# Start the first expert-output gathers during the routed phase and reorder the combine phase's gathers and second layer norm

A Trainium2 kernel in raw Bass, reviewed for correctness before it was run.

## The reference

~~~python
import numpy as np
import jax
import jax.numpy as jnp
def _softmax(x, axis=-1):
    return jax.nn.softmax(x, axis=axis)
def _gelu(x):
    return jax.nn.gelu(x, approximate=True)
def _silu(x):
    return jax.nn.silu(x)
def _sigmoid(x):
    return jax.nn.sigmoid(x)
def _layernorm(x, axis=-1, eps=1e-05):
    m = jnp.mean(x, axis=axis, keepdims=True)
    v = jnp.var(x, axis=axis, keepdims=True)
    return (x - m) / jnp.sqrt(v + eps)
def _scatter_add(tgt, idx, src, axis=0):
    return tgt.at[idx].add(src)
def _segment_sum(src, seg, n):
    return jax.ops.segment_sum(src, seg, n)
kernel_name = 'mk_seq_postln_d1_jaxref_r4_9d5e8f'
def setup_inputs(seed: int=0):
    np.random.seed(seed)
    _w = jnp.asarray
    def _L0_attn_setup():
        import jax, jax.numpy as jnp
        import numpy as np
        B, S, HID = (1, 1024, 512)
        NH, D = (16, 128)
        RATIO, TOPK, WIN = (4, 8, 128)
        ROPE_DIM = D // 2
        EPS = 1e-06
        NEG = -1e+30
        def rmsnorm(x, w):
            return x * jax.lax.rsqrt(jnp.mean(x * x, axis=-1, keepdims=True) + EPS) * w
        def apply_rope(x, pos):
            half = ROPE_DIM // 2
            inv = 1.0 / 10000.0 ** (jnp.arange(half, dtype=x.dtype) * (2.0 / ROPE_DIM))
            ang = pos.astype(x.dtype)[:, None] * inv[None, :]
            cos, sin = (jnp.cos(ang), jnp.sin(ang))
            x1, x2, rest = (x[..., :half], x[..., half:ROPE_DIM], x[..., ROPE_DIM:])
            return jnp.concatenate([x1 * cos - x2 * sin, x1 * sin + x2 * cos, rest], axis=-1)
        key = jax.random.key(seed)
        ks = jax.random.split(key, 16)
        n = jax.random.normal
        s = 0.02
        return {'hidden_states': n(ks[0], (B, S, HID), jnp.float32), 'Wq': n(ks[1], (HID, NH * D)) * s, 'bq': jnp.zeros((NH * D,)), 'Wcmp': n(ks[2], (HID, 1)) * s, 'bcmp': jnp.zeros((1,)), 'Wk': n(ks[3], (HID, D)) * s, 'bk': jnp.zeros((D,)), 'Wv': n(ks[4], (HID, D)) * s, 'bv': jnp.zeros((D,)), 'Wlk': n(ks[5], (HID, NH * D)) * s, 'blk': jnp.zeros((NH * D,)), 'Wlv': n(ks[6], (HID, NH * D)) * s, 'blv': jnp.zeros((NH * D,)), 'qn_w': jnp.ones((D,)), 'kn_w': jnp.ones((D,)), 'Wo': n(ks[7], (NH * D, HID)) * s, 'bo': jnp.zeros((HID,))}
    _L0_attn_in = _L0_attn_setup()
    def _L0_ffn_setup():
        import jax, jax.numpy as jnp
        import numpy as np
        DIM = 512
        INTER = 352
        E = 16
        TOPK = 4
        G = 4
        TOPK_G = 2
        N_SHARED = 2
        ROUTE_SCALE = 1.0
        INIT_STD = 0.02
        B, S = (1, 512)
        key = jax.random.key(seed)
        ks = jax.random.split(key, 9)
        std = INIT_STD
        x = jax.random.normal(ks[0], (B, S, DIM), jnp.float32)
        gate_w = jax.random.normal(ks[1], (E, DIM), jnp.float32) * std
        expert_bias = jnp.zeros((E,), jnp.float32)
        w1 = jax.random.normal(ks[2], (E, DIM, INTER), jnp.float32) * std
        w3 = jax.random.normal(ks[3], (E, DIM, INTER), jnp.float32) * std
        w2 = jax.random.normal(ks[4], (E, INTER, DIM), jnp.float32) * std
        sh = N_SHARED * INTER
        sw1 = jax.random.normal(ks[5], (DIM, sh), jnp.float32) * std
        sw3 = jax.random.normal(ks[6], (DIM, sh), jnp.float32) * std
        sw2 = jax.random.normal(ks[7], (sh, DIM), jnp.float32) * std
        return {'x': x, 'gate_w': gate_w, 'expert_bias': expert_bias, 'w1': w1, 'w2': w2, 'w3': w3, 'sw1': sw1, 'sw2': sw2, 'sw3': sw3}
    _L0_ffn_in = _L0_ffn_setup()
    _d = {'L0_attn_hidden_states': _L0_attn_in['hidden_states'], 'L0_attn_Wq': _L0_attn_in['Wq'], 'L0_attn_bq': _L0_attn_in['bq'], 'L0_attn_Wcmp': _L0_attn_in['Wcmp'], 'L0_attn_bcmp': _L0_attn_in['bcmp'], 'L0_attn_Wk': _L0_attn_in['Wk'], 'L0_attn_bk': _L0_attn_in['bk'], 'L0_attn_Wv': _L0_attn_in['Wv'], 'L0_attn_bv': _L0_attn_in['bv'], 'L0_attn_Wlk': _L0_attn_in['Wlk'], 'L0_attn_blk': _L0_attn_in['blk'], 'L0_attn_Wlv': _L0_attn_in['Wlv'], 'L0_attn_blv': _L0_attn_in['blv'], 'L0_attn_qn_w': _L0_attn_in['qn_w'], 'L0_attn_kn_w': _L0_attn_in['kn_w'], 'L0_attn_Wo': _L0_attn_in['Wo'], 'L0_attn_bo': _L0_attn_in['bo'], 'L0_ffn_gate_w': _L0_ffn_in['gate_w'], 'L0_ffn_expert_bias': _L0_ffn_in['expert_bias'], 'L0_ffn_w1': _L0_ffn_in['w1'], 'L0_ffn_w2': _L0_ffn_in['w2'], 'L0_ffn_w3': _L0_ffn_in['w3'], 'L0_ffn_sw1': _L0_ffn_in['sw1'], 'L0_ffn_sw2': _L0_ffn_in['sw2'], 'L0_ffn_sw3': _L0_ffn_in['sw3']}
    _x0 = _d['L0_attn_hidden_states']
    _d['L0_attn_hidden_states'] = jax.random.normal(jax.random.fold_in(jax.random.key(seed), 1), (1, 2048, 512), dtype=_x0.dtype)
    del _x0
    return _d
def reference(L0_attn_hidden_states, L0_attn_Wq, L0_attn_bq, L0_attn_Wcmp, L0_attn_bcmp, L0_attn_Wk, L0_attn_bk, L0_attn_Wv, L0_attn_bv, L0_attn_Wlk, L0_attn_blk, L0_attn_Wlv, L0_attn_blv, L0_attn_qn_w, L0_attn_kn_w, L0_attn_Wo, L0_attn_bo, L0_ffn_gate_w, L0_ffn_expert_bias, L0_ffn_w1, L0_ffn_w2, L0_ffn_w3, L0_ffn_sw1, L0_ffn_sw2, L0_ffn_sw3):
    def _L0_attn_ref(hidden_states, Wq, bq, Wcmp, bcmp, Wk, bk, Wv, bv, Wlk, blk, Wlv, blv, qn_w, kn_w, Wo, bo):
        import jax, jax.numpy as jnp
        import numpy as np
        B, S, HID = (1, 1024, 512)
        NH, D = (16, 128)
        RATIO, TOPK, WIN = (4, 8, 128)
        ROPE_DIM = D // 2
        EPS = 1e-06
        NEG = -1e+30
        def rmsnorm(x, w):
            return x * jax.lax.rsqrt(jnp.mean(x * x, axis=-1, keepdims=True) + EPS) * w
        def apply_rope(x, pos):
            half = ROPE_DIM // 2
            inv = 1.0 / 10000.0 ** (jnp.arange(half, dtype=x.dtype) * (2.0 / ROPE_DIM))
            ang = pos.astype(x.dtype)[:, None] * inv[None, :]
            cos, sin = (jnp.cos(ang), jnp.sin(ang))
            x1, x2, rest = (x[..., :half], x[..., half:ROPE_DIM], x[..., ROPE_DIM:])
            return jnp.concatenate([x1 * cos - x2 * sin, x1 * sin + x2 * cos, rest], axis=-1)
        Bq, Sq, _ = hidden_states.shape
        C = Sq // RATIO
        scale = 1.0 / jnp.sqrt(jnp.float32(D))
        pos = jnp.arange(Sq)
        q = (hidden_states @ Wq + bq).reshape(Bq, Sq, NH, D).transpose(0, 2, 1, 3)
        q = apply_rope(rmsnorm(q, qn_w), pos)
        w_log = (hidden_states @ Wcmp + bcmp).reshape(Bq, C, RATIO)
        w_cmp = jax.nn.softmax(w_log, axis=-1)
        entries = jnp.einsum('bcr,bcrh->bch', w_cmp, hidden_states.reshape(Bq, C, RATIO, HID))
        block_ends = jnp.arange(1, C + 1) * RATIO - 1
        ck = apply_rope(rmsnorm(entries @ Wk + bk, kn_w), block_ends)
        cv = entries @ Wv + bv
        sc = jnp.einsum('bhsd,bcd->bhsc', q, ck) * scale
        causal = block_ends[None, None, None, :] <= pos[None, None, :, None]
        sc = jnp.where(causal, sc, NEG)
        tv, ti = jax.lax.top_k(sc, TOPK)
        sel = (tv > NEG / 2).astype(sc.dtype)
        m = jnp.max(tv, axis=-1, keepdims=True)
        e = jnp.exp(tv - m) * sel
        pw = e / jnp.maximum(e.sum(axis=-1, keepdims=True), 1e-09)
        v_g = cv[jnp.arange(Bq)[:, None, None, None], ti]
        ctx_sparse = jnp.einsum('bhsk,bhskd->bhsd', pw, v_g)
        lk = apply_rope(rmsnorm((hidden_states @ Wlk + blk).reshape(Bq, Sq, NH, D).transpose(0, 2, 1, 3), kn_w), pos)
        lv = (hidden_states @ Wlv + blv).reshape(Bq, Sq, NH, D).transpose(0, 2, 1, 3)
        nc = Sq // WIN
        qc = q.reshape(Bq, NH, nc, WIN, D)
        def windowize(x):
            prev = jnp.pad(x, ((0, 0), (0, 0), (WIN, 0), (0, 0)))[:, :, :-WIN].reshape(Bq, NH, nc, WIN, D)
            cur = x.reshape(Bq, NH, nc, WIN, D)
            return jnp.concatenate([prev, cur], axis=3)
        kw, vw = (windowize(lk), windowize(lv))
        i = jnp.arange(WIN)[:, None]
        j = jnp.arange(2 * WIN)[None, :]
        rel = i + WIN - j
        band = (rel >= 0) & (rel <= WIN)
        kpos_ok = jnp.arange(nc)[:, None, None] * WIN - WIN + j[None] >= 0
        mask = band[None] & kpos_ok
        sl = jnp.einsum('bhcqd,bhckd->bhcqk', qc, kw) * scale
        sl = jnp.where(mask[None, None], sl, NEG)
        pl = jax.nn.softmax(sl, axis=-1)
        ctx_local = jnp.einsum('bhcqk,bhckd->bhcqd', pl, vw).reshape(Bq, NH, Sq, D)
        merged = (ctx_sparse + ctx_local) * 0.5
        out = merged.transpose(0, 2, 1, 3).reshape(Bq, Sq, NH * D) @ Wo + bo
        return out
    def _L0_ffn_ref(x, gate_w, expert_bias, w1, w2, w3, sw1, sw2, sw3):
        import jax, jax.numpy as jnp
        import numpy as np
        DIM = 512
        INTER = 352
        E = 16
        TOPK = 4
        G = 4
        TOPK_G = 2
        N_SHARED = 2
        ROUTE_SCALE = 1.0
        INIT_STD = 0.02
        B, S = (1, 512)
        b, s, d = x.shape
        T = b * s
        xf = x.reshape(T, d)
        scores = jax.nn.sigmoid(xf @ gate_w.T)
        original_scores = scores
        scores = scores + expert_bias
        sg = scores.reshape(T, G, E // G)
        group_scores = sg.max(axis=-1)
        _, gidx = jax.lax.top_k(group_scores, TOPK_G)
        gmask = jnp.zeros((T, G), bool).at[jnp.arange(T)[:, None], gidx].set(True)
        masked = jnp.where(gmask[:, :, None], sg, -jnp.inf).reshape(T, E)
        _, idx = jax.lax.top_k(masked, TOPK)
        w = jnp.take_along_axis(original_scores, idx, axis=1)
        w = w / jnp.sum(w, axis=-1, keepdims=True)
        w = w * ROUTE_SCALE
        cw = jnp.zeros((T, E), x.dtype).at[jnp.arange(T)[:, None], idx].add(w)
        h = jax.nn.silu(jnp.einsum('td,edh->teh', xf, w1)) * jnp.einsum('td,edh->teh', xf, w3)
        y = jnp.einsum('teh,ehd,te->td', h, w2, cw)
        z = jax.nn.silu(xf @ sw1) * (xf @ sw3) @ sw2
        return (y + z).reshape(b, s, d)
    x = L0_attn_hidden_states
    x = _layernorm(x + _L0_attn_ref(x, L0_attn_Wq, L0_attn_bq, L0_attn_Wcmp, L0_attn_bcmp, L0_attn_Wk, L0_attn_bk, L0_attn_Wv, L0_attn_bv, L0_attn_Wlk, L0_attn_blk, L0_attn_Wlv, L0_attn_blv, L0_attn_qn_w, L0_attn_kn_w, L0_attn_Wo, L0_attn_bo), axis=-1)
    x = _layernorm(x + _L0_ffn_ref(x, L0_ffn_gate_w, L0_ffn_expert_bias, L0_ffn_w1, L0_ffn_w2, L0_ffn_w3, L0_ffn_sw1, L0_ffn_sw2, L0_ffn_sw3), axis=-1)
    return x
_drawn_inputs = setup_inputs
def setup_inputs(seed=0):
    import zlib
    import numpy as np
    out = dict(_drawn_inputs(seed))
    spreads = {'L0_attn_bq': (0.0, 0.372),
     'L0_attn_bk': (0.0, 0.375),
     'L0_attn_bv': (0.0, 0.1),
     'L0_attn_blk': (0.0, 0.8),
     'L0_attn_blv': (0.0, 0.1),
     'L0_attn_qn_w': (1.0, 0.6),
     'L0_attn_kn_w': (1.0, 0.6),
     'L0_attn_bo': (0.0, 0.1),
     'L0_ffn_expert_bias': (0.0, 0.416)}
    factors = {'L0_ffn_gate_w': 3.775, 'L0_ffn_w1': 2.803, 'L0_ffn_w2': 2.745, 'L0_ffn_w3': 2.745}
    for name, (base, spread) in spreads.items():
        noise = np.random.default_rng([zlib.crc32(name.encode()), seed]).standard_normal(out[name].shape)
        drawn = base * np.exp(spread * noise) if base else spread * noise
        out[name] = jnp.asarray(drawn.astype(out[name].dtype))
    for name, factor in factors.items():
        out[name] = (out[name] * factor).astype(out[name].dtype)
    return out
~~~

## The kernel before

This version passed the check below.

Parts that the change does not touch are left out, as marked.

~~~python
from contextlib import ExitStack
import numpy as np
import concourse.bass as bass
from concourse import mybir
F32 = mybir.dt.float32
F32R = mybir.dt.float32r
BF16 = mybir.dt.bfloat16
I32 = mybir.dt.int32
U32 = mybir.dt.uint32
ALU = mybir.AluOpType
ACT = mybir.ActivationFunctionType
AX = mybir.AxisListType
P = 128
S = 2048
HID = 512
KC = HID // P
NH = 16
D = 128
NT = S // P
RATIO = 4
C = S // RATIO
CB = C // P
EPT = P // RATIO
TOPK = 8
ROT = D // 4
CH = 512
NCH = S // CH
TPC = CH // P
EPS = 1e-6
LN_EPS = 1e-5
NEG = -1e30
FLOOR = -1e29
TAKEN = 3e38
INTER = 352
HB = 3
E = 16
NSH = 2
EG = 4
G = E // EG
PICK = 4
PICK_G = 2
MAXT = PICK * NT + E + 2
EARLY = NCH - 1
RING = 4
QUARTERS = 4
WCOLS = 2 * KC * INTER + HB * HID
HEAD_COLS = 3 * KC * D + 2 + D
ROW = HID + E
BATCHES = ([(k, c) for k in range(3) for c in range(EARLY)]
           + [(3, 0), (0, 3), (3, 1), (1, 3), (3, 2), (2, 3), (3, 3)])
AHEAD = 0
def hb_rows(b):
    return min(P, INTER - b * P)
def wait_for(eng, sem, count):
    if isinstance(count, int) and count <= 0:
        return
    eng.wait_ge(sem, count)
def build(nc, t):
    ctx = ExitStack()
    with ctx:
        def sb(name, shape, dt=F32, stack=ctx):
            return stack.enter_context(nc.sbuf_tensor(name, shape, dt))
        def sem(name, stack=ctx):
            return stack.enter_context(nc.semaphore(name))
        bank = [ctx.enter_context(nc.psum_tensor(f"bank{i}", [P, CH], F32)) for i in range(8)]
        rows = sb("acc", [P, NT, ROW])
        acc = rows[:, :, 0:HID]
        ident = sb("ident", [P, P])
        xs = nc.dram_tensor("slots_in", [MAXT * P, ROW], F32, kind="Internal").ap()
        ys = nc.dram_tensor("slots_out", [MAXT * P, HID], F32, kind="Internal").ap()
        zero_sem = sem("slots_zeroed")
        zero_count = 16 * (MAXT // 2 + (MAXT - PICK * NT) // 2)
        norm1 = (sb("ln1_mv", [P, NT, 2]), sb("ln1_rstd", [P, NT]), sb("ln1_bias", [P, NT]), sb("ln1_stats", [P, 4, 6]))
        att = ExitStack()
        with att:
            attention(nc, t, bank, acc, ident, norm1, (xs, ys), zero_sem, zero_count,
                      lambda n, s, d=F32: sb(n, s, d, att), lambda n: sem(n, att), sb)
        feed_forward(nc, t, bank, rows, ident, xs, ys, [(zero_sem, zero_count)],
                     sb, sem)
def attention(nc, t, bank, acc, ident, norm1, slots_dram, zero_sem, zero_count, sb, sem, sb_for):
# ... lines 81 to 95 left out
    bias_rows = nc.dram_tensor("bias_rows", [NH, 2 * D], F32, kind="Internal").ap()
# ... lines 97 to 101 left out
    with s1:
        compress(nc, t, bank, xhi, xlo, acc, ident, rope, band, diag, ck_hi, ck_lo, cv, bqk, blv, bo, wraw, whi, wlo,
                 bias_rows, (w_in, b_in, blv_in, w_high, w_low, bo_in), lambda n, s, d=F32: sb_for(n, s, d, s1),
                 lambda n: once.append(nc.alloc_semaphore(name=n)) or once[-1])
# ... lines 106 to 109 left out
def compress(nc, t, bank, xhi, xlo, acc, ident, rope, band, diag, ck_hi, ck_lo, cv, bqk, blv, bo, wraw, whi, wlo,
# ... lines 111 to 155 left out
    with nc.Block() as block:
# ... lines 157 to 315 left out
        def _(dve):
# ... lines 317 to 345 left out
            def x_lows(c):
                for k in range(KC):
                    dve.wait_ge(x_high, c * KC + k + 1)
                    part = slice(c * CH, (c + 1) * CH)
                    dve.tensor_tensor(xlo[:, k, part], bank[4 + k][:, :], xhi[:, k, part].bitcast(F32),
                                      ALU.subtract).then_inc(x_low, 1)
            x_lows(0)
            for c in range(NCH):
# ... lines 354 to 356 left out
                turned_tile = bank[4 + c][:, :].rearrange("p (n s d) -> p n s d", n=TPC, s=2)
                part = rope[:, c * TPC:(c + 1) * TPC, :]
                weights = nw[:, :, 0:2 * ROT].unsqueeze(1).to_broadcast([P, TPC, 2, 2 * ROT])
                dve.tensor_tensor(part[:, :, 0:2 * P].rearrange("p n (g d) -> p n g d", g=2)[:, :, :, 0:2 * ROT],
                                  turned_tile[:, :, 0:1, :].to_broadcast([P, TPC, 2, 2 * ROT]), weights, ALU.mult)
                dve.tensor_tensor(part[:, :, 2 * P:3 * P].rearrange("p n (g d) -> p n g d", g=2),
# ... lines 363 to 394 left out
def heads(nc, t, bank, xhi, xlo, acc, ident, norm1, slots_dram, zero_sem, zero_count, rope, band, diag, qk_hi, qk_lo, cv,
          bqk, blv, bo, wraw, whi, wlo, bias_rows, head_sems, used_sems, sb, sem):
    w_in, b_in, blv_in, w_high, w_low, bo_in = head_sems
    KEEP = 4
    VKEEP = 8
    STEPS = 2 * NT
    W_AT = (1, 3, 5, 7)
    whi = [whi[0], sb("whi1", [P, KC, 3 * D], F32R)]
    wlo = [wlo[0], sb("wlo1", [P, KC, 3 * D], F32R)]
    WO_AT = 9
# ... lines 405 to 450 left out
    class At:
        def __init__(self, i, j, first, last):
            self.live = not (first and j < 0) and not (last and j >= STEPS)
            self.n = i * STEPS + j
# ... lines 455 to 461 left out
            self.final = last and 0 <= j < STEPS and j // NT == 1
    def steps(i, first=False, last=False):
        for j in range(-2 if first else 0, STEPS + (8 if last else 0)):
            yield lambda off, j=j: At(i, j + off, first, last)
# ... lines 466 to 477 left out
    def pe_scores(pe, a):
        n, tile, w = a.n, a.tile, width(a.tile)
        q = (qk_hi[:, a.two, :], qk_lo[:, a.two, :])
        def keys(first, count):
            return tuple(x[:, :, :].rearrange("p s d -> p (s d)")[:, first * P:first * P + count] for x in (qk_hi, qk_lo))
        wait_for(pe, s_taken, n)
        wait_for(pe, s_exp, n - 1)
        pe.wait_ge(s_qkl, n + 1)
        if in_one(tile):
            first = 2 if tile else 3
            dst = b_score[a.two][:, (first - 2) * P:2 * P + w]
            three_products(pe, dst, q, keys(first, (4 - first) * P + w), True, True).then_inc(s_sc, 1)
        else:
            three_products(pe, b_local[:, 0:2 * P], q, keys(2, 2 * P), True, True)
# ... lines 492 to 700 left out
    def pool_rope(pool, a):
# ... lines 702 to 711 left out
        swapped = cross[:, :, :].rearrange("p g (s d) -> p g s d", s=2)[:, :, ::-1, :]
        pool.tensor_tensor(part, part, swapped, ALU.add).then_inc(s_rope, 1)
    def pool_rstd(pool, a):
        pool.wait_ge(s_sq, a.n * 2 + 2)
# ... lines 716 to 736 left out
    NP = NH // 2
    with nc.Block() as block:
        @block.sync
        def _(sp):
# ... lines 741 to 753 left out
            def zero(n, dst, parts):
                part = dst.shape[1] // parts
                sp.dma_start(dst[n * 2 * P:(n + 1) * 2 * P, :].rearrange("(p a) (b d) -> p (a b) d", a=2, b=parts),
                             zeros[:, 0:part].unsqueeze(1).to_broadcast([P, 2 * parts, part])).then_inc(zero_sem, 16)
            load_wo(0)
            load_w(1)
# ... lines 760 to 793 left out
        def _(pool):
# ... lines 795 to 799 left out
            for i in range(NP):
                pool_pair(pool, i, first=i == 0, last=i == NP - 1)
def feed_forward(nc, t, bank, rows, ident, xs, ys, zeroed, sb_in, sem_in):
    whole = ExitStack()
    def sb(name, shape, dt=F32, stack=whole):
# ... lines 805 to 828 left out
def quarter(q):
    return slice(q * WCOLS // QUARTERS, (q + 1) * WCOLS // QUARTERS)
def three_products(pe, out, hi_lo_w, hi_lo_x, first, last):
    (wh_, wl_), (xh_, xl_) = hi_lo_w, hi_lo_x
    pe.matmul(out, wl_, xh_, start=first, stop=False)
# ... lines 834 to 838 left out
def w2_cols(b):
    at = 2 * KC * INTER + b * HID
    return at, at + HID
def gather_add(pool, acc, ys, slots, s_pick, b):
    if b >= 2:
        pool.wait_ge(s_pick[b % 2], 16 * TPC * (b // 2))
    k, c = BATCHES[b]
    for n in range(c * TPC, (c + 1) * TPC):
        pool.indirect_dma_start(acc[:, n, :], None, ys[:, :],
                                bass.IndirectOffsetOnAxis(ap=slots[:, n, k:k + 1], axis=0),
                                bounds_check=MAXT * P - 1, oob_is_err=False,
                                compute_op=ALU.add).then_inc(s_pick[b % 2], 16)
def front(nc, t, bank, rows, ident, xs, zeroed, slots, tile_expert, first_tile, neghalf, x, x_in,
          whi, wlo, staged, s_piece, sb, sem):
    acc = rows[:, :, 0:HID]
    share_of = rows[:, :, HID:ROW]
    NB = NSH * HB
    POOL_BLOCKS = 4
    RAWS = 3
    PAD = 8
    PIECES = 3 * QUARTERS
    st = ExitStack()
    with st:
# ... lines 862 to 934 left out
        with nc.Block() as block:
            @block.sync
            def _(sp):
# ... lines 938 to 951 left out
                for c in range(NCH):
                    sp.wait_ge(s_scat[c], 16 * TPC * PICK)
                sp.dma_start(x[:, :], xs[P:2 * P, :]).then_inc(x_in, 16)
            @block.tensor
            def _(pe):
# ... lines 957 to 975 left out
                def turn(c, k):
                    if c == 0:
                        pe.wait_ge(s_raw, (NCH - 1) * KC + k + 1)
                    else:
                        wait_for(pe, s_xlo, c * KC + k - 1)
                    if c == 1 and k == 0:
                        pe.wait_ge(s_count, 2)
                    for i in range(TPC):
# ... lines 984 to 986 left out
                def up(c, q):
# ... lines 988 to 990 left out
                    if q == 0:
                        pe.wait_ge(s_xlo, (c + 1) * KC)
                    if c == 0 and b == 0:
                        pe.wait_ge(s_wlo, (s + 1) * QUARTERS)
                    if m:
                        pe.wait_ge(s_silu, m)
                    else:
                        pe.wait_ge(s_lgc, NCH)
                    for w, dst, done in ((0, b_u1, s_u1), (1, b_u3, s_u3)):
                        if w:
                            wait_hid(pe, m - 1)
                        for k in range(KC):
                            at = w13_cols(w, k)[0] + b * P
                            mm = three_products(pe, dst[0:rows, :],
                                                (whi[:, seq_slot(s), at:at + rows], wlo[:, seq_slot(s), at:at + rows]),
                                                (xhi[:, k, :], xlo[:, k, :]), k == 0, k == KC - 1)
                        mm.then_inc(done, 1)
                def down(c, q):
                    m = c * NB + q
# ... lines 1010 to 1013 left out
                    for i in range(TPC):
                        if q == 0 and c:
                            pe.wait_ge(s_yadd, (c - 1) * TPC + i + 1)
                        cols = slice(i * P, (i + 1) * P)
                        mm = three_products(pe, b_y[i][:, :], (hhi[0:rows, m % 2, cols], hlo[0:rows, m % 2, cols]),
                                            (whi[0:rows, seq_slot(s), lo_:hi_], wlo[0:rows, seq_slot(s), lo_:hi_]),
                                            q == 0, q == NB - 1)
                        if q == NB - 1:
                            mm.then_inc(s_y, 1)
                    if q < NB - 1:
                        mm.then_inc(s_dn, 1)
                def counts():
                    pe.wait_ge(s_pick, 1)
                    picks = pickedb[:, :, :].rearrange("p n e -> p (n e)")
                    pe.matmul(b_count, trib[:, 0, :], picks, start=True, stop=False)
# ... lines 1029 to 1038 left out
                for i in range(NCH * KC):
                    if i + 2 < NCH * KC:
                        gate_turn(i + 2)
                    gate_logits(i)
                    if i % KC == 2 and i > KC:
                        logits_back(i // KC - 1)
                for k in range(KC):
                    turn(0, k)
                logits_back(NCH - 1)
                for c in range(EARLY):
                    up(c, 0)
                    for q in range(1, NB):
                        up(c, q)
                        more = q == NB - 1 and c + 1 < EARLY
                        if more:
                            turn(c + 1, 0)
                            turn(c + 1, 1)
                        down(c, q - 1)
                        if c == 0 and q == 3:
                            counts()
                        if more:
# ... lines 1060 to 1063 left out
            def _(act):
                def gate_raw(i):
                    act.wait_ge(s_turned, i + 1)
                    wait_for(act, s_gl, i - RAWS + 1)
                    act.copy(raw[:, i % RAWS, :], b_y[i % KC][:, :]).then_inc(s_raw, 1)
                def piece_high(i):
                    s, cols = piece(i)
                    act.wait_ge(s_piece[i % QUARTERS], 16 * (i // QUARTERS + 1))
                    act.copy(whi[:, s, cols], staged[:, cols]).then_inc(s_whi, 1)
                def x_high(c, k):
                    act.wait_ge(s_xt, c * KC + k + 1)
                    wait_for(act, s_u3, c * NB)
                    act.copy(xhi[:, k, :], x_bank(c, k)[:, :]).then_inc(s_xhi, 1)
                done = 0
                for i in range(NCH * KC):
                    gate_raw(i)
                    if i >= 7 and i % 2:
                        piece_high(done)
                        done += 1
                for k in range(KC):
                    x_high(0, k)
                act.wait_ge(s_gb, NCH)
                act.activation(sig[:, :, :], b_logits[:, 0:NT * E].rearrange("p (n e) -> p n e", e=E),
                               ACT.Sigmoid).then_inc(s_sig, 1)
                while done < 2 * QUARTERS:
                    piece_high(done)
                    done += 1
                for c in range(EARLY):
                    for q in range(NB):
                        m = c * NB + q
# ... lines 1094 to 1097 left out
                        if m < POOL_BLOCKS:
                            act.wait_ge(s_u3, m + 1)
                            act.copy(up3[0:rows, :], b_u3[0:rows, :]).then_inc(s_u3c, 1)
                        more = q == NB - 1 and c + 1 < EARLY
                        if more:
                            x_high(c + 1, 0)
                            x_high(c + 1, 1)
                        wait_hid(act, m)
                        if q == 1:
                            wait_for(act, s_y, c * TPC)
                        else:
                            wait_for(act, s_dn, c * (NB - 1) + max(q - 1, 0))
# ... lines 1110 to 1113 left out
                        for _ in range(2):
                            if done < PIECES:
                                piece_high(done)
                                done += 1
            @block.gpsimd
            def _(pool):
# ... lines 1120 to 1136 left out
                for n in range(NT):
                    for k in range(PICK):
                        pool.indirect_dma_start(xs[:, :], bass.IndirectOffsetOnAxis(ap=slots[:, n, k:k + 1], axis=0),
                                                rows[:, n, :], None, bounds_check=MAXT * P - 1,
                                                oob_is_err=False).then_inc(s_scat[n // TPC], 16)
                    if n % 2:
                        pool.wait_ge(s_scat[n // TPC], 16 * PICK * (n % TPC + 1))
                for c in range(NCH):
                    pool.wait_ge(s_scat[c], 16 * TPC * PICK)
            @block.vector
            def _(dve):
# ... lines 1148 to 1169 left out
                for x_ in (*runs, *tiles):
                    zeroed_ = x_[:, :, :] if len(x_.shape) == 3 else x_[:, :]
                    then(dve.memset(zeroed_, 0.0))
                then(dve.tensor_scalar(texp[:, 0:E], ramp[:, 0:E], float(P), None, ALU.mult))
# ... lines 1174 to 1203 left out
                dve.wait_ge(s_r, count[0])
                limit = best[:, :, PICK - 1:PICK].to_broadcast([P, NT, E])
                ties, run1, run2 = runs
                then(dve.tensor_tensor(cmp[:, :, :], choice[:, :, :], limit, ALU.is_gt))
                then(dve.tensor_tensor(by_tile(ties, 0), choice[:, :, :], limit, ALU.is_equal))
                then(dve.tensor_reduce(csum[:, :], cmp[:, :, :], AX.X, ALU.add))
                then(dve.tensor_scalar(csum[:, :], csum[:, :], -1.0, float(PICK), ALU.mult, ALU.add))
                upto_tie = running(ties, [run1, run2], by_tile)
                then(dve.tensor_tensor(choice[:, :, :], by_tile(upto_tie, 0),
# ... lines 1213 to 1215 left out
                picked = by_tile(ties, 0)
                dve.tensor_copy(pickedb[:, :, :], picked).then_inc(s_pick, 1)
                then(dve.tensor_tensor(sig[:, :, :], sig[:, :, :], picked, ALU.mult))
                then(dve.tensor_reduce(csum[:, :], sig[:, :, :], AX.X, ALU.add))
# ... lines 1220 to 1235 left out
                halves = (choice, cmp)
                for k in range(PICK):
                    then(dve.scalar_tensor_tensor(halves[k % 2][:, :, :], place, float(k + 1), slotf[:, :, :],
                                                  ALU.is_equal, ALU.mult))
                    then(dve.tensor_reduce(slot4[:, :, k:k + 1], halves[k % 2][:, :, :], AX.X, ALU.add))
                dve.tensor_copy(slots[:, :, :], slot4[:, :, :]).then_inc(s_slots, 1)
                def first_tiles():
                    then(dve.tensor_scalar(load[:, :], total, 1.0, None, ALU.add))
# ... lines 1244 to 1250 left out
                def add_shared(c):
                    dve.wait_ge(s_scat[c], 16 * TPC * PICK)
                    for i in range(TPC):
                        n = c * TPC + i
                        dve.wait_ge(s_y, n + 1)
                        dve.tensor_tensor(acc[:, n, :], acc[:, n, :], b_y[i][:, :], ALU.add).then_inc(s_yadd, 1)
                for m in range(POOL_BLOCKS, EARLY * NB):
                    c, q = divmod(m, NB)
                    more = q == NB - 1 and c + 1 < EARLY
                    hidden(dve, m)
                    if more:
                        x_low(c + 1, 0)
                        x_low(c + 1, 1)
                    hidden_low(dve, m)
                    if more:
                        x_low(c + 1, 2)
                        x_low(c + 1, 3)
                    if c and q == 0:
                        add_shared(c - 1)
                    if c == 1 and q == 3:
                        first_tiles()
                add_shared(EARLY - 1)
def routed(nc, t, bank, acc, ident, xs, ys, slots, tile_expert, first_tile, x, x_in, whi, wlo, staged, s_piece, s_pick,
           sb, sem):
    st = ExitStack()
    with st:
        xhi = sb("xshi", [P, KC, P], F32R, st)
        xlo = sb("xslo", [P, KC, P], F32R, st)
        gate = sb("sgate", [P, INTER], F32, st)
        hid = sb("shid", [P, INTER], F32, st)
        hhi = sb("shhi", [P, HB, P], F32R, st)
        hlo = sb("shlo", [P, HB, P], F32R, st)
        y = sb("yslot", [P, HID], F32, st)
        spare = sb("spare", [P, 4], F32, st)
        share = sb("slot_share", [P, 1], F32, st)
        st_in = [sem(f"staged_in{q}", st) for q in range(QUARTERS)]
        y_out = sem("yslot_out", st)
        s_share = sem("slot_share_copied", st)
        s_hi, s_w, s_xt, s_u1, s_u3, s_ht, s_dn, s_xhi, s_silu, s_hhi, s_y, s_xlo, s_h, s_hlo = (
            sem(n, st) for n in ("w_high", "w_ready", "m_xt", "m_up1", "m_up3", "m_ht", "m_down",
                                 "m_xhi", "m_silu", "m_hhi", "m_y", "m_xlo", "m_h", "m_hlo"))
        b_xt, b_ht, b_u1, b_u3, b_dn = bank[0], bank[1], bank[2], bank[3], bank[4]
        LAST = E + NSH - 1
        def first_of(eng, e):
            return eng.value_load(first_tile[0:1, e:e + 1], min_val=e + 1, max_val=MAXT - 2)
        def staged_in(eng, f, q):
            if f == 1:
                eng.wait_ge(s_piece[q], 16 * 4)
            else:
                eng.wait_ge(st_in[q], 16 * (f - 1))
        def flat(w):
            return w[:, :, :].rearrange("p s c -> p (s c)")
        with nc.Block() as block:
            @block.sync
            def _(sp):
                for f in range(2, LAST + 1):
                    for q in range(QUARTERS):
                        sp.wait_ge(s_w, (f - 1) * QUARTERS + q + 1)
                        sp.dma_start(staged[:, quarter(q)], t["wexp"][f, :, quarter(q)]).then_inc(st_in[q], 16)
            @block.gpsimd
            def _(pool):
                pool.memset(spare[:, :], 0.0).then_inc(s_w, QUARTERS)
                for f in range(1, LAST + 1):
                    if f >= RING:
                        free_at = first_of(pool, f - RING + 1)
                        pool.wait_ge(s_dn, free_at)
                        pool.tensor_tensor(spare[:, 0:1], spare[:, 1:2], spare[:, 1:2], ALU.add)
                    for q in range(QUARTERS):
                        done = (f - 1) * QUARTERS + q + 1
                        staged_in(pool, f, q)
                        pool.tensor_copy(whi[:, f % RING, quarter(q)], staged[:, quarter(q)]).then_inc(s_hi, 1)
                        pool.wait_ge(s_hi, done)
                        pool.tensor_tensor(wlo[:, f % RING, quarter(q)], staged[:, quarter(q)],
                                           whi[:, f % RING, quarter(q)].bitcast(F32), ALU.subtract).then_inc(s_w, 1)
                end = first_of(pool, E)
                pool.wait_ge(y_out, end * 16 + 16)
                pool.wait_ge(x_in, end * 16 + 16)
            @block.tensor
            def _(pe):
                def turn(g):
                    pe.wait_ge(x_in, g * 16)
                    if not isinstance(g, int):
                        pe.wait_ge(s_xlo, g - 1)
                    for k in range(KC):
                        mm = pe.transpose(b_xt[:, k * P:(k + 1) * P], x[:, k * P:(k + 1) * P], ident[:, :])
                    mm.then_inc(s_xt, 1)
                def up(g, w, slot):
                    if w == 0:
                        pe.wait_ge(s_xlo, g)
                    else:
                        pe.wait_ge(s_h, g)
                    dst = (b_u1, b_u3)[w][:, 0:INTER]
                    for k in range(KC):
                        lo_, hi_ = w13_cols(w, k)
                        mm = three_products(pe, dst, (xhi[:, k, :], xlo[:, k, :]),
                                            (whi[:, slot, lo_:hi_], wlo[:, slot, lo_:hi_]), k == 0, k == KC - 1)
# ... lines 1347 to 1364 left out
                for e in range(E):
                    pe.wait_ge(s_w, (e + 1) * QUARTERS)
                    with pe.Fori(first_of(pe, e), first_of(pe, e + 1)) as g:
                        up(g, 0, e % RING)
                        turn_hidden(g)
                        up(g, 1, e % RING)
                        turn(g + 1)
                        down(g)
                end = first_of(pe, E)
                turn_hidden(end)
                down(end)
            @block.scalar
            def _(act):
# ... lines 1378 to 1389 left out
                def y_store(g):
                    r = act.snap((g - 1) * P)
                    act.wait_ge(s_dn, g)
                    act.wait_ge(y_out, g * 16)
                    act.copy(y[:, :], b_dn[:, :]).then_inc(s_y, 1)
                    act.wait_ge(s_y, g)
                    act.dma_start(ys[bass.ds(r, P), :], y[:, :]).then_inc(y_out, 16)
                x_high(1)
                load(2)
                end = first_of(act, E)
                with act.Fori(1, end) as g:
                    act.wait_ge(s_u1, g)
# ... lines 1402 to 1409 left out
            def _(dve):
# ... lines 1411 to 1427 left out
                dve.memset(hid[:, :], 0.0).then_inc(s_h, 1)
                dve.memset(y[:, :], 0.0).then_inc(y_out, 16)
                slot_share(1)
                x_low(1)
                end = first_of(dve, E)
                with dve.Fori(1, end) as g:
                    h_low(g)
# ... lines 1435 to 1442 left out
def combine(nc, t, bank, acc, ident, ys, slots, mv, rstd, neghalf, stats, whi, wlo, s_pick, sb, sem):
    st = ExitStack()
    with st:
        NB = NSH * HB
        LATE = EARLY * TPC
        spare_hi = whi[:, 2, :]
        xhi, xlo = (spare_hi[:, j * KC * CH:(j + 1) * KC * CH].rearrange("p (k c) -> p k c", k=KC) for j in range(2))
        hhi, hlo = (wlo[:, j, 0:NB * CH].rearrange("p (b c) -> p b c", b=NB) for j in (2, 3))
        gate = [sb(f"late_gate{i}", [P, CH], F32, st) for i in range(2)]
        hid = [sb("late_hid", [P, CH], F32, st)] * 2
        s_st, s_mv, s_eps, s_pow, s_done, s_store = (sem(x, st) for x in (
            "ln2_stats", "ln2_mv", "ln2_eps", "ln2_pow", "ln2_done", "ln2_store"))
        s_xt, s_xhi, s_xlo, s_up, s_silu, s_hid, s_hhi, s_hlo, s_y, s_late = (sem(x, st) for x in (
            "late_xt", "late_xhi", "late_xlo", "late_up", "late_silu", "late_hid", "late_hhi", "late_hlo", "late_y",
            "late_added"))
        s_bias = sem("ln2_bias", st)
        b_y = (bank[6], bank[7], bank[0], bank[1])
        def slot(s):
            return (E + s) % RING
        def added(eng, c):
            b = BATCHES.index((PICK - 1, c))
            eng.wait_ge(s_pick[b % 2], 16 * TPC * (b // 2 + 1))
        def norms(n):
            return slice(n, n + TPC) if n < LATE else slice(n, n + 1)
        STARTS = [*range(0, LATE, TPC), *range(LATE, NT)]
        with nc.Block() as block:
            @block.tensor
            def _(pe):
                for k in range(KC):
                    wait_for(pe, s_xlo, k - 1)
                    for i in range(TPC):
                        mm = pe.transpose(bank[k % 2][:, i * P:(i + 1) * P], acc[:, LATE + i, k * P:(k + 1) * P],
                                          ident[:, :])
                    mm.then_inc(s_xt, 1)
                pe.wait_ge(s_xlo, KC)
                for q in range(NB):
                    s, b = divmod(q, HB)
                    rows = hb_rows(b)
                    wait_for(pe, s_hid, q - 1)
                    for w in range(2):
                        for k in range(KC):
                            at = w13_cols(w, k)[0] + b * P
                            mm = three_products(pe, bank[2 + 2 * w + q % 2][0:rows, :],
                                                (whi[:, slot(s), at:at + rows], wlo[:, slot(s), at:at + rows]),
                                                (xhi[:, k, :], xlo[:, k, :]), k == 0, k == KC - 1)
                    mm.then_inc(s_up, 1)
                for i in range(TPC):
                    cols = slice(i * P, (i + 1) * P)
                    for q in range(NB):
                        if i == 0:
                            pe.wait_ge(s_hlo, q + 1)
                        s, b = divmod(q, HB)
                        rows = hb_rows(b)
                        lo_, hi_ = w2_cols(b)
                        mm = three_products(pe, b_y[i][:, :], (hhi[0:rows, q, cols], hlo[0:rows, q, cols]),
                                            (whi[0:rows, slot(s), lo_:hi_], wlo[0:rows, slot(s), lo_:hi_]),
                                            q == 0, q == NB - 1)
                    mm.then_inc(s_y, 1)
            @block.scalar
            def _(act):
                for k in range(KC):
                    act.wait_ge(s_xt, k + 1)
                    act.copy(xhi[:, k, :], bank[k % 2][:, :]).then_inc(s_xhi, 1)
                def silu(q):
                    rows = hb_rows(q % HB)
                    act.wait_ge(s_up, q + 1)
                    act.activation(gate[q % 2][0:rows, :], bank[2 + q % 2][0:rows, :], ACT.Silu).then_inc(s_silu, 1)
                def normed(j):
                    act.wait_ge(s_bias, j + 1)
                    for n in range(*norms(STARTS[j]).indices(NT)):
                        act.activation(acc[:, n, :], acc[:, n, :], ACT.Identity, bias=mv[:, n, 1:2],
                                       scale=rstd[:, n:n + 1]).then_inc(s_done, 1)
                silu(0)
                for q in range(NB):
                    rows = hb_rows(q % HB)
                    act.wait_ge(s_hid, q + 1)
                    act.copy(hhi[0:rows, q, :], hid[q % 2][0:rows, :]).then_inc(s_hhi, 1)
                    if q + 1 < NB:
                        silu(q + 1)
                    if q >= 4:
                        normed(q - 4)
                for j in range(2, len(STARTS)):
                    normed(j)
            @block.gpsimd
            def _(pool):
                def power(j):
                    part = norms(STARTS[j])
                    size = len(range(*part.indices(NT)))
                    pool.wait_ge(s_eps, j + 1)
                    pool.tensor_tensor(rstd[:, part], rstd[:, part], neghalf[:, 0:1].to_broadcast([P, size]),
                                       ALU.pow).then_inc(s_pow, 1)
                pool.wait_ge(s_xhi, KC)
                pool.wait_ge(s_xlo, KC)
                for b in range(AHEAD, len(BATCHES)):
                    if b == len(BATCHES) - 1:
                        pool.wait_ge(s_pick[(b - 1) % 2], 16 * TPC * ((b - 1) // 2 + 1))
                    gather_add(pool, acc, ys, slots, s_pick, b)
                    if b == len(BATCHES) - 3:
                        power(0)
                for j in range(1, len(STARTS)):
                    power(j)
            @block.vector
            def _(dve):
                def moments(n):
                    dve.bn_stats(stats[:, n % 2, :], acc[:, n, :]).then_inc(s_st, 1)
                    dve.wait_ge(s_st, n + 1)
                    dve.bn_aggr(mv[:, n, :], stats[:, n % 2, :]).then_inc(s_mv, 1)
                def shifted(j):
                    part = norms(STARTS[j])
                    dve.wait_ge(s_mv, part.stop)
                    dve.tensor_scalar(rstd[:, part], mv[:, part, 1], LN_EPS, None, ALU.add).then_inc(s_eps, 1)
                def less_mean(j):
                    part = norms(STARTS[j])
                    dve.wait_ge(s_pow, j + 1)
                    dve.scalar_tensor_tensor(mv[:, part, 1], mv[:, part, 0], -1.0, rstd[:, part],
                                             ALU.mult, ALU.mult).then_inc(s_bias, 1)
                def late_block(q):
                    rows = hb_rows(q % HB)
                    dve.wait_ge(s_silu, q + 1)
                    dve.tensor_tensor(hid[q % 2][0:rows, :], gate[q % 2][0:rows, :], bank[4 + q % 2][0:rows, :],
                                      ALU.mult).then_inc(s_hid, 1)
                    dve.wait_ge(s_hhi, q + 1)
                    dve.tensor_tensor(hlo[0:rows, q, :], hid[q % 2][0:rows, :], hhi[0:rows, q, :].bitcast(F32),
                                      ALU.subtract).then_inc(s_hlo, 1)
                for k in range(KC):
                    dve.wait_ge(s_xhi, k + 1)
                    dve.tensor_tensor(xlo[:, k, :], bank[k % 2][:, :], xhi[:, k, :].bitcast(F32),
                                      ALU.subtract).then_inc(s_xlo, 1)
                for q in range(NB):
                    late_block(q)
                    if q % 2 == 0:
                        added(dve, q // 2)
                    moments(2 * q)
                    moments(2 * q + 1)
                    if q % 2:
                        shifted(q // 2)
                    if q >= 3 and q % 2:
                        less_mean(q // 2 - 1)
                added(dve, EARLY)
                for n in range(LATE, NT):
                    dve.wait_ge(s_y, n - LATE + 1)
                    dve.tensor_tensor(acc[:, n, :], acc[:, n, :], b_y[n - LATE][:, :], ALU.add).then_inc(s_late, 1)
                    dve.wait_ge(s_late, n - LATE + 1)
                    moments(n)
                    shifted(n - LATE + EARLY)
                    less_mean(n - LATE + EARLY - 1)
                less_mean(len(STARTS) - 1)
            @block.sync
            def _(sp):
                for n in range(NT):
                    sp.wait_ge(s_done, n + 1)
                    sp.dma_start(t["out"][n * P:(n + 1) * P, :], acc[:, n, :]).then_inc(s_store, 16)
                sp.wait_ge(s_store, 16 * NT)
def kernel(**inputs):
    import concourse.bacc as bacc
    from concourse.bass_utils import run_bass_kernel_spmd as run
    a = {n.replace("L0_attn_", "").replace("L0_ffn_", "f_"): np.ascontiguousarray(x) for n, x in inputs.items()}
    x = a["hidden_states"][0]
    def by_head(w):
        return w.reshape(KC, P, NH, D).transpose(2, 1, 0, 3).reshape(NH, P, KC * D)
    wh = np.concatenate([
        by_head(a["Wq"]), by_head(a["Wlk"]), by_head(a["Wlv"]),
        a["bq"].reshape(NH, D, 1), a["blk"].reshape(NH, D, 1),
        np.broadcast_to(a["blv"].reshape(NH, 1, D), (NH, P, D)),
    ], axis=2)
    w1 = np.concatenate([a["f_w1"], a["f_sw1"].reshape(HID, NSH, INTER).transpose(1, 0, 2)])
    w3 = np.concatenate([a["f_w3"], a["f_sw3"].reshape(HID, NSH, INTER).transpose(1, 0, 2)])
    w2 = np.concatenate([a["f_w2"], a["f_sw2"].reshape(NSH, INTER, HID)])
    ne = E + NSH
    w2 = np.concatenate([w2, np.zeros((ne, HB * P - INTER, HID), np.float32)], axis=1)
    w13 = np.stack([w1, w3], axis=1).reshape(ne, 2, KC, P, INTER).transpose(0, 3, 1, 2, 4).reshape(ne, P, -1)
    wexp = np.concatenate([w13, w2.reshape(ne, HB, P, HID).transpose(0, 2, 1, 3).reshape(ne, P, -1)], axis=2)
# ... lines 1615 to 1635 left out
    t = {n: nc.dram_tensor(f"in_{n}", v.shape, F32, kind="ExternalInput").ap() for n, v in arrays.items()}
    out = nc.dram_tensor("out", [1, S, HID], F32, kind="ExternalOutput").ap()
# ... lines 1638 to 1642 left out
~~~

## The change

The pool engine is idle once the last expert weights are split. It now uses that time to gather-add each token's lowest-numbered pick for the first three chunks while the last experts still run. Four distinct experts out of sixteen put the lowest pick at expert 12 or below, so it waits only until the tiles of experts 0 to 12 are stored. The combine phase issues the other thirteen batches in a new order and runs the late shared-expert blocks without interruption. It then normalises chunks 0, 1, 3 and 2 as their last gathers land.

~~~diff
--- before.py
+++ after.py
@@ -45,11 +45,11 @@
 QUARTERS = 4
 WCOLS = 2 * KC * INTER + HB * HID
 HEAD_COLS = 3 * KC * D + 2 + D
 ROW = HID + E
-BATCHES = ([(k, c) for k in range(3) for c in range(EARLY)]
-           + [(3, 0), (0, 3), (3, 1), (1, 3), (3, 2), (2, 3), (3, 3)])
-AHEAD = 0
+BATCHES = ([(0, c) for c in range(EARLY)]
+           + [(1, 0), (1, 1), (1, 2), (0, 3), (2, 0), (2, 1), (1, 3), (2, 2), (3, 0), (2, 3), (3, 1), (3, 3), (3, 2)])
+AHEAD = EARLY
 def hb_rows(b):
     return min(P, INTER - b * P)
 def wait_for(eng, sem, count):
     if isinstance(count, int) and count <= 0:
@@ -1280,9 +1280,9 @@
         hid = sb("shid", [P, INTER], F32, st)
         hhi = sb("shhi", [P, HB, P], F32R, st)
         hlo = sb("shlo", [P, HB, P], F32R, st)
         y = sb("yslot", [P, HID], F32, st)
-        spare = sb("spare", [P, 4], F32, st)
+        spare = sb("spare", [P, 5], F32, st)
         share = sb("slot_share", [P, 1], F32, st)
         st_in = [sem(f"staged_in{q}", st) for q in range(QUARTERS)]
         y_out = sem("yslot_out", st)
         s_share = sem("slot_share_copied", st)
@@ -1321,8 +1321,15 @@
                         pool.tensor_copy(whi[:, f % RING, quarter(q)], staged[:, quarter(q)]).then_inc(s_hi, 1)
                         pool.wait_ge(s_hi, done)
                         pool.tensor_tensor(wlo[:, f % RING, quarter(q)], staged[:, quarter(q)],
                                            whi[:, f % RING, quarter(q)].bitcast(F32), ALU.subtract).then_inc(s_w, 1)
+                def stored_through(e):
+                    pool.wait_ge(y_out, first_of(pool, e + 1) * 16 + 16)
+                    at = E - e
+                    pool.tensor_tensor(spare[:, at:at + 1], spare[:, 1:2], spare[:, 1:2], ALU.add)
+                stored_through(E - PICK)
+                for b in range(AHEAD):
+                    gather_add(pool, acc, ys, slots, s_pick, b)
                 end = first_of(pool, E)
                 pool.wait_ge(y_out, end * 16 + 16)
                 pool.wait_ge(x_in, end * 16 + 16)
             @block.tensor
@@ -1463,9 +1470,9 @@
             b = BATCHES.index((PICK - 1, c))
             eng.wait_ge(s_pick[b % 2], 16 * TPC * (b // 2 + 1))
         def norms(n):
             return slice(n, n + TPC) if n < LATE else slice(n, n + 1)
-        STARTS = [*range(0, LATE, TPC), *range(LATE, NT)]
+        ORDER = [0, TPC, *range(LATE, NT), 2 * TPC]
         with nc.Block() as block:
             @block.tensor
             def _(pe):
                 for k in range(KC):
@@ -1508,9 +1515,9 @@
                     act.wait_ge(s_up, q + 1)
                     act.activation(gate[q % 2][0:rows, :], bank[2 + q % 2][0:rows, :], ACT.Silu).then_inc(s_silu, 1)
                 def normed(j):
                     act.wait_ge(s_bias, j + 1)
-                    for n in range(*norms(STARTS[j]).indices(NT)):
+                    for n in range(*norms(ORDER[j]).indices(NT)):
                         act.activation(acc[:, n, :], acc[:, n, :], ACT.Identity, bias=mv[:, n, 1:2],
                                        scale=rstd[:, n:n + 1]).then_inc(s_done, 1)
                 silu(0)
                 for q in range(NB):
@@ -1518,42 +1525,38 @@
                     act.wait_ge(s_hid, q + 1)
                     act.copy(hhi[0:rows, q, :], hid[q % 2][0:rows, :]).then_inc(s_hhi, 1)
                     if q + 1 < NB:
                         silu(q + 1)
-                    if q >= 4:
-                        normed(q - 4)
-                for j in range(2, len(STARTS)):
+                for j in range(len(ORDER)):
                     normed(j)
             @block.gpsimd
             def _(pool):
                 def power(j):
-                    part = norms(STARTS[j])
+                    part = norms(ORDER[j])
                     size = len(range(*part.indices(NT)))
                     pool.wait_ge(s_eps, j + 1)
                     pool.tensor_tensor(rstd[:, part], rstd[:, part], neghalf[:, 0:1].to_broadcast([P, size]),
                                        ALU.pow).then_inc(s_pow, 1)
                 pool.wait_ge(s_xhi, KC)
                 pool.wait_ge(s_xlo, KC)
                 for b in range(AHEAD, len(BATCHES)):
-                    if b == len(BATCHES) - 1:
-                        pool.wait_ge(s_pick[(b - 1) % 2], 16 * TPC * ((b - 1) // 2 + 1))
                     gather_add(pool, acc, ys, slots, s_pick, b)
-                    if b == len(BATCHES) - 3:
-                        power(0)
-                for j in range(1, len(STARTS)):
+                for j in range(len(ORDER)):
                     power(j)
             @block.vector
             def _(dve):
+                done = [0]
                 def moments(n):
+                    done[0] += 1
                     dve.bn_stats(stats[:, n % 2, :], acc[:, n, :]).then_inc(s_st, 1)
-                    dve.wait_ge(s_st, n + 1)
+                    dve.wait_ge(s_st, done[0])
                     dve.bn_aggr(mv[:, n, :], stats[:, n % 2, :]).then_inc(s_mv, 1)
                 def shifted(j):
-                    part = norms(STARTS[j])
-                    dve.wait_ge(s_mv, part.stop)
+                    part = norms(ORDER[j])
+                    dve.wait_ge(s_mv, done[0])
                     dve.tensor_scalar(rstd[:, part], mv[:, part, 1], LN_EPS, None, ALU.add).then_inc(s_eps, 1)
                 def less_mean(j):
-                    part = norms(STARTS[j])
+                    part = norms(ORDER[j])
                     dve.wait_ge(s_pow, j + 1)
                     dve.scalar_tensor_tensor(mv[:, part, 1], mv[:, part, 0], -1.0, rstd[:, part],
                                              ALU.mult, ALU.mult).then_inc(s_bias, 1)
                 def late_block(q):
@@ -1569,29 +1572,27 @@
                     dve.tensor_tensor(xlo[:, k, :], bank[k % 2][:, :], xhi[:, k, :].bitcast(F32),
                                       ALU.subtract).then_inc(s_xlo, 1)
                 for q in range(NB):
                     late_block(q)
-                    if q % 2 == 0:
-                        added(dve, q // 2)
-                    moments(2 * q)
-                    moments(2 * q + 1)
-                    if q % 2:
-                        shifted(q // 2)
-                    if q >= 3 and q % 2:
-                        less_mean(q // 2 - 1)
-                added(dve, EARLY)
-                for n in range(LATE, NT):
-                    dve.wait_ge(s_y, n - LATE + 1)
-                    dve.tensor_tensor(acc[:, n, :], acc[:, n, :], b_y[n - LATE][:, :], ALU.add).then_inc(s_late, 1)
-                    dve.wait_ge(s_late, n - LATE + 1)
-                    moments(n)
-                    shifted(n - LATE + EARLY)
-                    less_mean(n - LATE + EARLY - 1)
-                less_mean(len(STARTS) - 1)
+                for j, first in enumerate(ORDER):
+                    part = norms(first)
+                    if first <= LATE:
+                        added(dve, first // TPC)
+                    for n in range(*part.indices(NT)):
+                        if n >= LATE:
+                            dve.wait_ge(s_y, n - LATE + 1)
+                            dve.tensor_tensor(acc[:, n, :], acc[:, n, :], b_y[n - LATE][:, :], ALU.add).then_inc(s_late, 1)
+                            dve.wait_ge(s_late, n - LATE + 1)
+                        moments(n)
+                    shifted(j)
+                    if j:
+                        less_mean(j - 1)
+                less_mean(len(ORDER) - 1)
             @block.sync
             def _(sp):
-                for n in range(NT):
-                    sp.wait_ge(s_done, n + 1)
+                order = [n for first in ORDER for n in range(*norms(first).indices(NT))]
+                for i, n in enumerate(order):
+                    sp.wait_ge(s_done, i + 1)
                     sp.dma_start(t["out"][n * P:(n + 1) * P, :], acc[:, n, :]).then_inc(s_store, 16)
                 sp.wait_ge(s_store, 16 * NT)
 def kernel(**inputs):
     import concourse.bacc as bacc
~~~

## The check

The check is the build for the chip, then a run in the instruction-level simulator with its race detector on. The run must end, and the outputs must be finite and agree with the reference within bounds. The ways it can end:

A. it passes
B. a data race: two accesses to the same memory (SBUF, PSUM or DRAM) that nothing orders, a PSUM bank conflict among them
C. a semaphore race: a wait that different increments can meet, or an increment or clear that is not ordered with a wait and can change what the wait sees
D. deadlock or hang: instructions wait on each other for ever, whether the build finds the cycle, the simulator stops, or the run times out
E. NaN or inf turns up in an output or on the way
F. wrong values: finite, but they differ from the reference by more than the check allows
G. a read of memory that was never written or still holds another tile's data, or an access out of bounds
H. the build refuses the kernel: no space, an operand or instruction that the hardware rules do not allow, or a check of the builder such as low-precision accumulation
I. the chip stops the program with an error

## The review, before the run

**Early gather against the `ys` stores.** This is the riskiest part.
- Act's `y_store(g)` writes tile g-1, and `y_out` starts at 16 from the `y` memset. Tile T is therefore stored when `y_out` reaches 16(T+2).
- The last tile of expert 12 is first_tile[13]-1, which needs 16·first_tile[13]+16. `first_of(pool, e + 1) * 16 + 16` with e=12 is exactly that.
- Each store waits for the one before it (`act.wait_ge(y_out, g * 16)`), so a partial count cannot satisfy the wait.
- `place` equal to k+1 is a running rank over experts. Rank 0 of four picks is at most expert 12, so the rows read are already stored.
- Stores of later tiles proceed at the same time, but to other rows. A checker that took the gather's source as all of `ys[:, :]` would see a race, or unwritten rows. The front phase keeps eight scatters into `xs[:, :]` in flight and passed, which suggests indirect accesses are tracked by row. The partial zeroing of `ys` leaves some doubt.

**`acc` during routed.** The three early batches touch chunks 0 to 2 only. `add_shared` finished those chunks in front, and nothing in the visible routed code touches `acc`. Chunk 3, which PE transposes in combine, is gathered only after the `s_xhi` and `s_xlo` waits.

**Batch order.** All 16 (k, c) pairs occur once.
- The chunks run 0,1,2,0,1,2,3,0,1,3,2,0,3,1,3,2, with no equal neighbours.
- Batch b waits for b-2, so only neighbours overlap, and accumulates into one row never do. The Trainium DMA page asks for the earlier DMA's semaphore before an accumulate to the same bytes. Dropping the old final wait is therefore sound.
- The last picks are at b=11, 13, 14 and 15. The waits are `s_pick[1]`≥384, `s_pick[1]`≥448, `s_pick[0]`≥512 and `s_pick[1]`≥512. Earlier batches of each chunk are covered by pool's own waits.
- Routed itself has no `s_pick` wait for batches 1 and 2. `acc`, `slots`, `ys` and `s_pick` all persist, and b=3 and b=4 wait for them.

**`spare`.** Column 4 needs width 5, which it now has. The memset covers it, and the memset is ordered through `s_w` and the staged loads. The extra four bytes per partition matter little.

**Norm bookkeeping.** ORDER is 0, 4, 12, 13, 14, 15, 8, covering 16 rows.
- `done[0]` replaces `n + 1` and `part.stop`, giving 4, 8, 9, 10, 11, 12, 16.
- Stats parity still alternates at 7→12 and 15→8.
- `s_eps`, `s_pow` and `s_bias` each count seven, in the same order on every engine. `sp` stores in the same order as act's `s_done`.
- `first <= LATE` calls `added` for chunks 0, 1, 3 and 2, and skips 13 to 15, which 12 already covered.

**Deadlock.** Pool issues all gathers without needing DVE beyond `s_xlo`, and then runs the powers. DVE's `less_mean(0)` comes after `shifted(1)`, so pool can reach it. The early gathers come after all weight splits, so PE is not starved.

**`late_hid`.** Both entries are one buffer. Formerly `moments` and its waits separated the blocks; now the low-part read of block q is followed directly by the write of block q+1. Act's read is ordered by `s_hhi`. The remaining hazard is read before write on DVE alone. The Trainium VectorE page describes the next op starting after the pipe empties and reports stale data only for read-after-write, so this order should be safe.

**PSUM banks.** PE still waits for `s_xlo` before reusing banks 0 and 1, and the `s_hid` waits are unchanged.

**Numerics.** The fp32 order of additions into each row of `acc` does not change.

The early gather beside the running `ys` stores deserves the least trust, then the back-to-back use of `late_hid`.

Chances: A 0.63, B 0.17, C 0.02, D 0.03, E 0.05, F 0.02, G 0.06, H 0.02, I 0.00
Forecast: A

## The result

The version failed with a data race.

~~~text
RaceCondition: Single-core race (core 0)
WRITE(late_hid) without proper synchronization with prior op READ(late_hid) which is DVE instruction #3972, but this WRITE is only synchronized with DVE instructions through #3971.
Prior Instruction I-31999 : DVE TensorTensor wait:S[late_hhi]>=1 out=[dt.float32r@ring_lo_set+13056:[[17408, 128], [1, 512]]] in=[dt.float32@late_hid_set:[[512, 128], [1, 512]], dt.float32@ring_lo_set+8704:[[17408, 128], [1, 512]]] op=AluOpType.subtract  update:S[late_hlo]++1
Current Instruction I-32001 : DVE TensorTensor wait:S[late_silu]>=2 out=[dt.float32@late_hid_set:[[512, 128], [1, 512]]] in=[dt.float32@late_gate1_set:[[512, 128], [1, 512]], dt.float32@bank5_set:[[512, 128], [1, 512]]] op=AluOpType.mult  update:S[late_hid]++1
~~~

## The repair

A later version passed the same check. Against the failing version:

~~~diff
--- before.py
+++ after.py
@@ -1556,18 +1556,19 @@
                     dve.tensor_scalar(rstd[:, part], mv[:, part, 1], LN_EPS, None, ALU.add).then_inc(s_eps, 1)
                 def less_mean(j):
                     part = norms(ORDER[j])
                     dve.wait_ge(s_pow, j + 1)
                     dve.scalar_tensor_tensor(mv[:, part, 1], mv[:, part, 0], -1.0, rstd[:, part],
                                              ALU.mult, ALU.mult).then_inc(s_bias, 1)
                 def late_block(q):
                     rows = hb_rows(q % HB)
                     dve.wait_ge(s_silu, q + 1)
+                    wait_for(dve, s_hlo, q)
                     dve.tensor_tensor(hid[q % 2][0:rows, :], gate[q % 2][0:rows, :], bank[4 + q % 2][0:rows, :],
                                       ALU.mult).then_inc(s_hid, 1)
                     dve.wait_ge(s_hhi, q + 1)
                     dve.tensor_tensor(hlo[0:rows, q, :], hid[q % 2][0:rows, :], hhi[0:rows, q, :].bitcast(F32),
                                       ALU.subtract).then_inc(s_hlo, 1)
                 for k in range(KC):
                     dve.wait_ge(s_xhi, k + 1)
                     dve.tensor_tensor(xlo[:, k, :], bank[k % 2][:, :], xhi[:, k, :].bitcast(F32),
                                       ALU.subtract).then_inc(s_xlo, 1)
~~~

## Why

**The two instructions.** `late_hid` is allocated once: `hid = [sb("late_hid", [P, CH], F32, st)] * 2`. Both `hid[0]` and `hid[1]` therefore name the same bytes, and `hid[q % 2]` gives no double buffering.

In `late_block(q)` DVE multiplies into `hid`, waits for `s_hhi`, then subtracts, reading `hid` and raising `s_hlo`. The prior instruction waits for `late_hhi` at 1, which is `q + 1` for q=0. Its output at `ring_lo_set+13056` agrees: `hlo` is slot 3 of `wlo`, and 3 × `WCOLS` = 3 × 4352 = 13056. So it is the subtract of block 0.

The current instruction waits for `late_silu` at 2 and reads `late_gate1` and bank 5, so it is the multiply of block 1. It overwrites what the subtract of block 0 reads.

**What is proven at that point.** The multiply of block 1 waits only for `s_silu` at 2. ACT raises that after its copy of block 0, which waited for `s_hid` at 1, raised by the multiply of block 0. PE's side of the chain, `s_up`, adds nothing here: `wait_for(pe, s_hid, q - 1)` returns at once for block 1, and for later blocks it waits for `s_hid` too. No path includes `s_hlo`. DVE thus knows that block 0's multiply has completed, but not the subtract that comes after it. This fits the message: the read is #3972, and the write is synchronised only through #3971. That #3971 is block 0's multiply is an inference.

**Why the earlier version passed.** There, each `late_block(q)` was followed by `moments(2 * q)` and `moments(2 * q + 1)`. Each runs `bn_stats` with an increment of `s_st` and then `dve.wait_ge(s_st, n + 1)`. Those `bn_stats` stand after the subtract in DVE order, so seeing one complete covered the subtract. The waits were written for `stats`, but they also protected `late_hid`. The change moved all of `moments` behind the block loop, leaving `for q in range(NB): late_block(q)` with nothing between subtract and multiply.

**The repair.** It adds one line before the multiply, `wait_for(dve, s_hlo, q)`. Only the subtracts increment `s_hlo`, one per block, so a value of q means that the subtracts of blocks 0 to q-1 are complete. For q=0 `wait_for` returns at once. The increment comes from an earlier instruction on the same queue, so no cycle arises.

This is a real cure. It states the missing dependency through a completion semaphore, and it covers all five pairs of neighbouring blocks, not only the reported one.

Nothing else was altered. The early gather in the routed phase, the new `BATCHES`, the dropped wait before the last batch, the wider `spare`, `ORDER` and the `done[0]` counts are all in the version that passed.

**Another way.** Two separate `late_hid` buffers should also work. Block q+2's multiply would follow `s_silu` at q+3, which implies block q+1's multiply, which stands after block q's subtract. That costs 2 KiB more per partition; not run, and whether the space exists is not shown.

**Not settled.** Only the first conflict is printed. That blocks 2 to 5 would be reported too follows from the code, not from a run.

## On a chip

Nothing shown settles it: the engine takes both instructions in order, and the Trainium skill's "VectorE: DVE Perf Modes" page measures stale data only for a read after a write, while saying that an instruction that is not held may start before the earlier one has finished. Here the later instruction overwrites what the earlier one reads, and no measurement of that order is shown, so harm is possible in principle but undemonstrated.

## The review in hindsight

The review found the right buffer and the right pair: "now the low-part read of block q is followed directly by the write of block q+1". It also saw that `moments` had separated them.

The step that went wrong is the next one: "reports stale data only for read-after-write, so this order should be safe". That answers whether a chip would show wrong data. The check included a race detector, which here wanted a semaphore path. The page relied on also calls the drain no visibility fence and says that an unheld instruction starts earlier, so it did not close the point either.

The code shows that there is no such path. Tracing `s_silu` at q+2 back through ACT reaches `s_hid`, never `s_hlo`, and in combine only PE waits for `s_hlo`. The kernel's own habit of waiting on its own engine, as in `dve.wait_ge(s_st, done[0])`, was a sign that program order alone is not always accepted, though that wait guards a read after a write.

The review instead ranked the early gather first, and that part passed unchanged in the repaired version. Its clearances of the batch order, the norm counts and `spare` held as well.

## What to carry to other kernels

When instructions are moved out of a loop, list every wait that leaves with them and ask which other buffers those waits were ordering by accident. For a buffer used again on one engine, name the semaphore whose increment proves that the last reader has completed; program order on VectorE did not satisfy the race detector even for a write after a read. Check whether a list indexed with `% 2` really holds two buffers.
